# A change to a kernel

A Trainium2 kernel in Tile. Each change is traced through the code before it is run; then its result is given, and at the end why.

## The inputs

From the reference program:

~~~python
kernel_name = 'mk_conv_attn_hybrid_d2_conv_nchw96_e6d9df'
~~~

The reference program's inputs, by name, type and shape:

~~~text
x: float32 [8, 96, 64, 64]
L0_conv_norm_w: float32 [96]
L0_conv_norm_b: float32 [96]
L0_conv_in_proj_w: float32 [384, 96]
L0_conv_in_proj_b: float32 [384]
L0_conv_conv_w: float32 [192, 1, 3, 3]
L0_conv_conv_b: float32 [192]
L0_conv_x_proj_w: float32 [4, 38, 192]
L0_conv_dt_proj_w: float32 [4, 192, 6]
L0_conv_dt_proj_b: float32 [4, 192]
L0_conv_A_log: float32 [4, 192, 16]
L0_conv_Ds: float32 [4, 192]
L0_conv_out_norm_w: float32 [192]
L0_conv_out_norm_b: float32 [192]
L0_conv_out_proj_w: float32 [96, 192]
L0_conv_out_proj_b: float32 [96]
L1_attn_Wqkv: float32 [96, 288]
L1_attn_bqkv: float32 [288]
L1_attn_Wff: float32 [96, 96]
L1_attn_bff: float32 [96]
L1_ffn_W1: float32 [384, 96]
L1_ffn_b1: float32 [384]
L1_ffn_W2: float32 [96, 384]
L1_ffn_b2: float32 [96]
~~~

## The kernel

This version passes the check below. Parts that the changes do not touch are left out, as marked.

~~~python
from contextlib import ExitStack
import numpy as np
import concourse.bass as bass
import concourse.tile as tile
from concourse import mybir
from concourse._compat import with_exitstack
from concourse.masks import make_identity
F32 = mybir.dt.float32
F16 = mybir.dt.float16
BF16 = mybir.dt.bfloat16
F8 = mybir.dt.float8e5
AF = mybir.ActivationFunctionType
ALU = mybir.AluOpType
PSUM = bass.MemoryType.PSUM
DRAM = bass.MemoryType.DRAM
DIM = 96
DI = 192
NS = 16
RK = 6
KD = 4
HH = 64
L = HH * HH
F = 512
# ... lines 24 to 30 stand in the diff
    nc = tc.nc
    x, out = a["x"], a["out"]
    npair = x.shape[0] // 2
    const = ctx.enter_context(tc.tile_pool(name="const", bufs=1))
    dram = ctx.enter_context(tc.tile_pool(name="scratch", bufs=2, space=DRAM))
    def load(name, shape, dtype=F32, part=None):
        t = const.tile(shape, dtype, name=f"c_{name}")
        nc.sync.dma_start(t if part is None else t[part], a[name])
        return t
    nc.scalar.preload_act_table_set(LOGEXP)
    ident = const.tile([128, 128], F32, name="ident")
    make_identity(nc, ident)
    eps5 = const.tile([128, 1], F32, name="eps5")
    nc.vector.memset(eps5, 1e-5)
    gmat = load("gmat", [DIM, DIM])
# ... lines 46 to 75 stand in the diff
    b2q = const.tile([DIM, 1], F32, name="b2q")
    with tc.tile_pool(name="wprep", bufs=1) as wp:
        w1 = wp.tile([DIM, HID], F32, name="w1")
        nc.sync.dma_start(w1, a["w1T"])
        nc.vector.tensor_copy(w1q, w1, saturate=False)
        w2 = wp.tile([128, 3, DIM], F32, name="w2")
        nc.sync.dma_start(w2, a["w2T"])
        nc.vector.tensor_copy(w2q, w2, saturate=False)
        b1 = wp.tile([128, 3], F32, name="b1")
        nc.sync.dma_start(b1, a["b1"])
        b18 = wp.tile([128, 3], F8, name="b18")
        nc.vector.tensor_copy(b18, b1, saturate=False)
        nc.vector.tensor_copy(b1q, b18)
        b2 = wp.tile([DIM, 1], F32, name="b2")
        nc.sync.dma_start(b2, a["b2"])
        b28 = wp.tile([DIM, 1], F8, name="b28")
        nc.vector.tensor_copy(b28, b2, saturate=False)
        nc.vector.tensor_copy(b2q, b28)
    def half(T):
        return 1 if T == 2 else 0
    def front(pair, xi, zs, ybuf):
        with ExitStack() as st:
            p1 = st.enter_context(tc.tile_pool(name="p1", bufs=1))
            tmp = st.enter_context(tc.tile_pool(name="p1t", bufs=2))
            ps = st.enter_context(tc.tile_pool(name="p1ps", bufs=4, space=PSUM))
            diag = p1.tile([128, 2, 9, 128], F32, name="diag")
            for j in range(2):
                for t in range(9):
                    nc.vector.tensor_scalar(
                        diag[:, j, t, :], ident, convw[:, j, t : t + 1], None, ALU.mult
                    )
            pad = [t.rearrange("p (h w) -> p h w", w=HH + 2) for t in ybuf]
            for t in ybuf:
                nc.gpsimd.memset(t, 0.0)
            xts = []
            for b in range(2):
                xt = p1.tile([DIM, L], F32, name="xt", bufs=2)
                xts.append(xt)
                nc.sync.dma_start(xt, x[2 * pair + b])
                bst = tmp.tile([DIM, NCH, 6], F32, name="bst")
                for c in range(NCH):
                    nc.vector.bn_stats(bst[:, c, :], xt[:, bass.ts(c, F)])
                mv = tmp.tile([DIM, 2], F32, name="mv")
                nc.vector.bn_aggr(mv, bst.rearrange("p c s -> p (c s)"))
                gps = ps.tile([128, F], F32, name="gps", tag="ps")
                nc.tensor.matmul(gps[:DIM, 0:1], gmat, mv[:, 0:1], start=True, stop=True)
                gm = tmp.tile([DIM, 1], F32, name="gm")
                nc.vector.tensor_copy(gm, gps[:DIM, 0:1])
                gd = tmp.tile([DIM, 1], F32, name="gd")
                nc.vector.tensor_tensor(gd, mv[:, 0:1], gm, ALU.subtract)
                gv = tmp.tile([DIM, 1], F32, name="gv")
                nc.vector.scalar_tensor_tensor(gv, gd, gd, mv[:, 1:2], ALU.mult, ALU.add)
                vps = ps.tile([128, F], F32, name="vps", tag="ps")
                nc.tensor.matmul(vps[:DIM, 0:1], gmat, gv, start=True, stop=True)
                gr = tmp.tile([DIM, 1], F32, name="gr")
                nc.scalar.activation(gr, vps[:DIM, 0:1], AF.Ln, bias=eps5[:DIM])
                nc.scalar.activation(gr, gr, AF.Exp, scale=-0.5)
                nc.vector.tensor_scalar(xt, xt, gm, gr, ALU.subtract, ALU.mult)
                for c in range(NCH):
                    cs = bass.ts(c, F)
                    cps = ps.tile([128, F], F32, name="cps", tag="ps")
                    nc.tensor.matmul(cps[:DIM], c96, xt[:, cs], start=True, stop=True)
                    sq = tmp.tile([DIM, F], F32, name="sq")
                    nc.scalar.activation(sq, cps[:DIM], AF.Square)
                    vp = ps.tile([128, F], F32, name="vp", tag="ps")
                    nc.tensor.matmul(vp[:DIM], j96, sq, start=True, stop=True)
                    rs = tmp.tile([DIM, F], F32, name="rs")
                    nc.scalar.activation(rs, vp[:DIM], AF.Ln, bias=eps5[:DIM])
                    nc.scalar.activation(rs, rs, AF.Exp, scale=-0.5)
                    nc.vector.tensor_tensor(xt[:, cs], cps[:DIM], rs, ALU.mult)
                    nc.vector.tensor_scalar(xt[:, cs], xt[:, cs], nw, nb, ALU.mult, ALU.add)
            for b in range(2):
                xt = xts[b]
                lo = slice(64 * b, 64 * b + 64)
# ... lines 150 to 184 stand in the diff
                    pc = ps.tile([128, F], F32, name="pc", tag="ps")
                    for t in range(9):
                        dy, dx = divmod(t, 3)
                        nc.tensor.matmul(
                            pc, diag[:, half(T), t, :],
# ... lines 190 to 393 stand in the diff
            big = st.enter_context(tc.tile_pool(name="tb", bufs=1))
            tmp = st.enter_context(tc.tile_pool(name="tt", bufs=3))
            ps = st.enter_context(tc.tile_pool(name="tps", bufs=6, space=PSUM))
            psm = st.enter_context(tc.tile_pool(name="tpm", bufs=1, space=PSUM))
            def bank(name):
                return ps.tile([128, F], F32, name=name, tag="ps")
            def norm(src, dst, **kw):
                cp = bank("ncp")
                nc.tensor.matmul(cp[:DIM], c96, src, start=True, stop=True)
                sq = tmp.tile([DIM, F], F32, name="nsq")
                nc.scalar.activation(sq, cp[:DIM], AF.Square)
                vp = bank("nvp")
                nc.tensor.matmul(vp[:DIM], j96, sq, start=True, stop=True)
                rs = tmp.tile([DIM, F], F32, name="nrs")
                nc.scalar.activation(rs, vp[:DIM], AF.Ln, bias=eps5[:DIM])
                nc.scalar.activation(rs, rs, AF.Exp, scale=-0.5)
                nc.vector.tensor_tensor(dst, cp[:DIM], rs, ALU.mult, **kw)
            tn = [big.tile([DIM + 1, L], F32, name=f"tn{b}") for b in range(2)]
            for b in range(2):
                nc.gpsimd.memset(tn[b][DIM : DIM + 1], 1.0)
            pm = [psm.tile([128, F], F32, name=f"pm{b}", tag=f"pm{b}") for b in range(2)]
            nblk = L // 128
            for c in range(NCH):
                for b in range(2):
                    norm(t1[b][:, bass.ts(c, F)], tn[b][0:DIM, bass.ts(c, F)])
                for b in range(2):
                    for i in range(2 * c, 2 * c + 2):
                        pk = bank("pk")
                        for j in range(2):
                            nc.tensor.matmul(
                                pk[:, j * 2 * DIM : (j + 1) * 2 * DIM],
                                tn[b][:, bass.ts(2 * i + j, 128)], wkv, start=True, stop=True,
                            )
                        kv = tmp.tile([128, 2, 2, DIM], F32, name="kv")
# ... lines 428 to 436 left out
            for b in range(2):
# ... lines 438 to 450 left out
                hm.append(hb)
            def ffn(b, c):
                cs = bass.ts(c, F)
                pa = bank("pa")
                nc.tensor.matmul(pa[:DIM], hm[b], tn[b][:, cs], start=True, stop=True)
                t2 = tmp.tile([DIM, F], F32, name="t2")
                nc.vector.tensor_tensor(t2, t1[b][:, cs], pa[:DIM], ALU.add)
                tq = tmp.tile([DIM, F], F8, name="tq")
                norm(t2, tq, saturate=False)
                yield
                hq = tmp.tile([128, 3, F], F8, name="hq")
                for m in range(3):
                    p1 = bank("pf1")
                    nc.tensor.matmul(p1, w1q[:, bass.ts(m, 128)], tq, start=True, stop=True)
                    h16 = tmp.tile([128, F], F16, name="h16")
                    nc.scalar.activation(h16, p1, AF.Copy)
                    nc.vector.tensor_scalar(h16, h16, b1q[:, m : m + 1], 0.0, ALU.add, ALU.max)
                    nc.vector.tensor_copy(hq[:, m], h16, saturate=False)
                yield
                p2 = bank("pf2")
                for m in range(3):
                    nc.tensor.matmul(
                        p2[:DIM], w2q[:, m], hq[:, m], start=(m == 0), stop=(m == 2)
                    )
                y16 = tmp.tile([DIM, F], F16, name="y16")
                nc.scalar.activation(y16, p2[:DIM], AF.Copy)
                nc.vector.tensor_scalar(y16, y16, b2q, None, ALU.add)
                ot = tmp.tile([DIM, F], F32, name="ot")
                nc.gpsimd.tensor_tensor(ot, t2, y16, ALU.add)
                nc.sync.dma_start(out[2 * pair + b, :, cs], ot)
            going = []
            work = [(b, c) for c in range(NCH) for b in range(2)]
            for i in range(len(work) + 2):
                if i < len(work):
# ... lines 485 to 504 stand in the diff
        return np.ascontiguousarray(
            np.stack([v[:128], np.concatenate([v[128:], v[128:]])], axis=1)
        )
    d = {}
    x = np.asarray(i["x"], f)
    d["x"] = np.ascontiguousarray(x.reshape(x.shape[0], DIM, L))
    d["nw"] = np.asarray(i["L0_conv_norm_w"], f).reshape(DIM, 1)
# ... lines 512 to 548 stand in the diff
    waug = np.concatenate([wqkv, bqkv[None]], axis=0)
    d["wkv"] = np.ascontiguousarray(waug[:, DIM:])
    d["wqT"] = np.ascontiguousarray(waug[:, :DIM].T)
    d["wff"] = np.asarray(i["L1_attn_Wff"], f)
    d["bff"] = np.asarray(i["L1_attn_bff"], f).reshape(1, DIM)
    d["w1T"] = np.ascontiguousarray(np.asarray(i["L1_ffn_W1"], f).T)
    d["b1"] = np.ascontiguousarray(np.asarray(i["L1_ffn_b1"], f).reshape(3, 128).T)
    d["w2T"] = np.ascontiguousarray(
        np.asarray(i["L1_ffn_W2"], f).T.reshape(3, 128, DIM).transpose(1, 0, 2)
    )
    d["b2"] = np.asarray(i["L1_ffn_b2"], f).reshape(DIM, 1)
    e = np.arange(DIM)
    d["gmat"] = ((e[:, None] // 3 == e[None] // 3) / 3.0).astype(f)
# ... lines 562 to 585 stand in the diff
    import concourse.tile as _tile
    from concourse import mybir as _mybir
    from concourse.bass_utils import run_bass_kernel_spmd as _run
    arrays = {f"in_{n}_dram": v for n, v in _lay_out(inputs).items()}
    shape = tuple(inputs["x"].shape)
    nc = _bacc.Bacc("TRN2", target_bir_lowering=False, num_devices=1)
    aps = {}
    for n, v in arrays.items():
        t = nc.dram_tensor(n, v.shape, _mybir.dt.from_np(v.dtype), kind="ExternalInput")
        aps[n[3:-5]] = t.ap()
    o = nc.dram_tensor("out_0_dram", (shape[0], DIM, L), F32, kind="ExternalOutput")
    aps["out"] = o.ap()
    with _tile.TileContext(nc) as tc:
        vss_attn_ffn(tc, aps)
    r = _run(nc, [arrays], core_ids=[0])
    return r.results[0]["out_0_dram"].reshape(shape)
~~~

## The check

Each version is built for the chip and then run in the instruction-level simulator with its race detector on. The run must end, and the outputs must be finite and agree with the reference within bounds. A version can fail by a data race, a semaphore race, a deadlock, NaN or inf, wrong values, a read of memory that it has not written, or a refusal by the build. The simulator fills memory that was never written with NaN and refuses most reads of bytes that still belong to an earlier tile. Tile gives a tile its slot at its first write; tiles of one tag take their slots in the order in which the code first writes them, while other ready work may be reordered; a deadlock over slots is found when the kernel is built.

## Change 1, to the kernel above

~~~diff
--- before.py
+++ after.py
@@ -24,7 +24,13 @@
 NCH = L // F
 ROWS = F // HH
 HID = 384
-HG = 4
+TC = 128
+NT = L // TC
+NR = 4
+NI = 12
+SEG = TC + 1
+W6 = 6 * SEG
+HQ = TC // 4
 LOGEXP = "natural_log_exp_and_others"
 @with_exitstack
 def vss_attn_ffn(ctx: ExitStack, tc: tile.TileContext, a: dict):
@@ -46,30 +52,40 @@
     c96 = load("c96", [DIM, DIM])
     j96 = load("j96", [DIM, DIM])
     hmask = load("hmask", [DIM, DIM])
-    c192 = load("c192", [128, 6, 128])
-    j192 = load("j192", [128, 6, 128])
-    sel = load("sel", [128, 3, NS, 128], BF16)
+    c192 = load("c192", [DIM, 2, DIM])
+    j192 = load("j192", [DIM, DIM])
     nw = load("nw", [DIM, 1])
     nb = load("nb", [DIM, 1])
     winT = load("winT", [DIM, 2 * DI])
-    inb = load("inb", [128, 2, 2])
+    inb = load("inb", [128, 2])
+    inz = load("inz", [DIM, 2])
     convw = load("convw", [128, 2, 9])
     convb = load("convb", [128, 2])
     dtb = load("dtb", [128, KD, 2])
-    ds = load("ds", [128, 2, KD])
-    onw = load("onw", [128, 2])
-    onb = load("onb", [128, 2])
-    woT = load("woT", [128, 2, DIM])
+    xw = load("xw", [128, KD, 3, 76])
+    dtw = const.tile([128, KD, 3, 128], F32, name="dtw")
+    nc.sync.dma_start(dtw[64:76], a["dtw"])
+    ds = load("ds", [DIM, 2, KD])
+    onw = load("onw", [DIM, 2])
+    onb = load("onb", [DIM, 2])
+    woT = load("woT", [DIM, 2, DIM])
     outb = load("outb", [DIM, 1])
     wkv = load("wkv", [DIM + 1, 2 * DIM])
     wqT = load("wqT", [DIM, DIM + 1])
     wff = load("wff", [DIM, DIM])
     bff = load("bff", [DIM + 1, DIM], part=slice(DIM, DIM + 1))
-    amat = load("alog", [128, KD, 2, NS])
-    nc.scalar.activation(amat, amat, AF.Exp)
-    nc.vector.tensor_scalar(amat, amat, -1.0, None, ALU.mult)
-    dsum = const.tile([128, 2], F32, name="dsum")
+    dsum = const.tile([DIM, 2], F32, name="dsum")
     nc.vector.tensor_reduce(dsum, ds, mybir.AxisListType.X, ALU.add)
+    awd = dram.tile([KD, 128, NI * 128], F32, name="awd", bufs=1)
+    with tc.tile_pool(name="aprep", bufs=2) as wp:
+        amask = wp.tile([128, NI * 128], F32, name="amask", bufs=1)
+        nc.sync.dma_start(amask, a["amask"])
+        for k in range(KD):
+            aw = wp.tile([128, NI * 128], F32, name="awp")
+            nc.sync.dma_start(aw, a["alog"][k])
+            nc.scalar.activation(aw, aw, AF.Exp)
+            nc.vector.tensor_tensor(aw, aw, amask, ALU.mult)
+            nc.sync.dma_start(awd[k], aw)
     w1q = const.tile([DIM, HID], F8, name="w1q")
     w2q = const.tile([128, 3, DIM], F8, name="w2q")
     b1q = const.tile([128, 3], F32, name="b1q")
@@ -150,35 +166,31 @@
                 for c in range(NCH):
                     cs = bass.ts(c, F)
                     r0 = c * ROWS
-                    for j in range(2):
-                        pm = ps.tile([128, F], F32, name="pm", tag="ps")
+                    pm = ps.tile([128, F], F32, name="pm", tag="ps")
+                    nc.tensor.matmul(pm, winT[:, 0:128], xt[:, cs], start=True, stop=True)
+                    pl = ps.tile([128, F], F32, name="pl", tag="ps")
+                    nc.tensor.matmul(pl[lo], winT[:, 128:DI], xt[:, cs], start=True, stop=True)
+                    nc.scalar.activation(
+                        pad[b][:, r0 + 1 : r0 + 1 + ROWS, 1 : HH + 1],
+                        pm.rearrange("p (h w) -> p h w", w=HH),
+                        AF.Identity, bias=inb[:, 0:1],
+                    )
+                    nc.scalar.activation(
+                        pad[2][lo, r0 + 1 : r0 + 1 + ROWS, 1 : HH + 1],
+                        pl[lo].rearrange("p (h w) -> p h w", w=HH),
+                        AF.Identity, bias=inb[lo, 1:2],
+                    )
+                    zt = tmp.tile([DIM, 2, F], F32, name="zt")
+                    for g in range(2):
+                        pz = ps.tile([128, F], F32, name="pz", tag="ps")
                         nc.tensor.matmul(
-                            pm, winT[:, j * DI : j * DI + 128], xt[:, cs], start=True, stop=True
-                        )
-                        pl = ps.tile([128, F], F32, name="pl", tag="ps")
-                        nc.tensor.matmul(
-                            pl[lo], winT[:, j * DI + 128 : (j + 1) * DI], xt[:, cs],
+                            pz[:DIM], winT[:, DI + g * DIM : DI + (g + 1) * DIM], xt[:, cs],
                             start=True, stop=True,
                         )
-                        if j == 0:
-                            nc.scalar.activation(
-                                pad[b][:, r0 + 1 : r0 + 1 + ROWS, 1 : HH + 1],
-                                pm.rearrange("p (h w) -> p h w", w=HH),
-                                AF.Identity, bias=inb[:, 0, 0:1],
-                            )
-                            nc.scalar.activation(
-                                pad[2][lo, r0 + 1 : r0 + 1 + ROWS, 1 : HH + 1],
-                                pl[lo].rearrange("p (h w) -> p h w", w=HH),
-                                AF.Identity, bias=inb[lo, 0, 1:2],
-                            )
-                        else:
-                            zt = tmp.tile([128, 2, F], F32, name="zt")
-                            nc.scalar.activation(zt[:, 0], pm, AF.Silu, bias=inb[:, 1, 0:1])
-                            nc.scalar.activation(
-                                zt[lo, 1], pl[lo], AF.Silu, bias=inb[lo, 1, 1:2]
-                            )
-                            nc.sync.dma_start(zs[b, :, cs], zt[:, 0])
-                            nc.sync.dma_start(zs[2, lo, cs], zt[lo, 1])
+                        nc.scalar.activation(
+                            zt[:, g], pz[:DIM], AF.Silu, bias=inz[:, g : g + 1]
+                        )
+                    nc.sync.dma_start(zs[b, :, :, cs].rearrange("g p l -> p g l"), zt)
             for T in range(3):
                 for c in range(NCH):
                     r0 = c * ROWS
@@ -190,204 +202,305 @@
                             pad[T][:, r0 + dy : r0 + dy + ROWS, dx : dx + HH],
                             start=(t == 0), stop=(t == 8),
                         )
-                    silu = nc.scalar.activation(
+                    nc.scalar.activation(
                         xi[T][:, bass.ts(c, F)], pc, AF.Silu, bias=convb[:, half(T) : half(T) + 1]
                     )
-            with tc.issue_after(silu.ins):
-                nc.scalar.preload_act_table_set(LOGEXP)
-    def scan(xi, y):
+    def spread(dst, T, src, n=64):
+        if T < 2:
+            nc.sync.dma_start(dst(DI * T, 128), src)
+        else:
+            for b in range(2):
+                nc.sync.dma_start(dst(DI * b + 128, 64), src[n * b : n * b + n])
+    def prepare(xi, us, dl, du, bs, cs_):
         with ExitStack() as st:
-            wk = st.enter_context(tc.tile_pool(name="wk", bufs=2))
-            pr = st.enter_context(tc.tile_pool(name="pr", bufs=1))
-            wt = st.enter_context(tc.tile_pool(name="wt", bufs=3))
-            psb = st.enter_context(tc.tile_pool(name="psb", bufs=3, space=PSUM))
-            psc = st.enter_context(tc.tile_pool(name="psc", bufs=2, space=PSUM))
-            psy = st.enter_context(tc.tile_pool(name="psy", bufs=2, space=PSUM))
-            psm = st.enter_context(tc.tile_pool(name="psm", bufs=1, space=PSUM))
-            def view(t, k, c):
-                if k % 2 == 0:
-                    return t[:, bass.ts(c, F)].rearrange("p (h w) -> p h w", w=HH)
-                return t.rearrange("p (h w) -> p w h", w=HH)[:, bass.ts(c, ROWS), :]
-            def rows(t):
-                return t.rearrange("p (h w) -> p h w", w=HH)
+            tmp = st.enter_context(tc.tile_pool(name="p2", bufs=3))
+            ps = st.enter_context(tc.tile_pool(name="p2ps", bufs=3, space=PSUM))
+            pd = st.enter_context(tc.tile_pool(name="p2pd", bufs=4, space=PSUM))
+            for T in range(3):
+                spread(lambda o, n: us[o : o + n], T, xi[T])
+            duv = du.rearrange("k c s r i t -> k c (s r i) t")
+            for o in range(2):
+                for c in range(NCH):
+                    cs = bass.ts(c, F)
+                    if o == 0:
+                        u = [t[:, cs] for t in xi]
+                    else:
+                        u = []
+                        for T in range(3):
+                            ut = tmp.tile([128, F], F32, name=f"u{T}", bufs=2)
+                            nc.gpsimd.tensor_copy(
+                                ut.rearrange("p (w h) -> p w h", h=HH),
+                                xi[T].rearrange("p (h w) -> p w h", w=HH)[:, bass.ts(c, ROWS), :],
+                            )
+                            u.append(ut)
+                    for k in (o, o + 2):
+                        pt = ps.tile([128, F], F32, name="pt")
+                        for T in range(3):
+                            nc.tensor.matmul(
+                                pt[:76], xw[:, k, T], u[T], start=(T == 0), stop=(T == 2)
+                            )
+                        S = tmp.tile([128, F], F32, name="S")
+                        nc.scalar.activation(S[:76], pt[:76], AF.Copy)
+                        nc.sync.dma_start(bs[k, :, cs], S[0:32])
+                        nc.sync.dma_start(cs_[k, :, cs], S[32:64])
+                        for T in range(3):
+                            pq = pd.tile([128, F], F32, name="pq")
+                            nc.tensor.matmul(
+                                pq, dtw[64:76, k, T], S[64:76], start=True, stop=True
+                            )
+                            d = tmp.tile([128, F], F32, name="delta")
+                            nc.scalar.activation(
+                                d, pq, AF.Softplus, bias=dtb[:, k, half(T) : half(T) + 1]
+                            )
+                            q = tmp.tile([128, F], F32, name="du")
+                            nc.vector.tensor_tensor(q, d, u[T], ALU.mult)
+                            j = slice(c * F // TC, (c + 1) * F // TC)
+                            spread(
+                                lambda o, n: duv[k, j, o : o + n].rearrange("j p t -> p j t"),
+                                T, q.rearrange("p (j t) -> p j t", t=TC),
+                            )
+                            for i in range(4):
+                                spread(
+                                    lambda o, n: dl[k, j, i, o // 4 : (o + n) // 4]
+                                    .rearrange("j p t -> p j t"),
+                                    T, d[i::4].rearrange("p (j t) -> p j t", t=TC), 16,
+                                )
+            nc.scalar.preload_act_table_set(LOGEXP)
+    def scan(dl, du, bs, cs_, ys):
+        with ExitStack() as st:
+            st.enter_context(tc.manual_schedule())
+            one = st.enter_context(tc.tile_pool(name="s1", bufs=1))
+            wk = st.enter_context(tc.tile_pool(name="s2", bufs=2))
+            ring = st.enter_context(tc.tile_pool(name="s4", bufs=4))
+            pp = st.enter_context(tc.tile_pool(name="sps", bufs=1, space=PSUM))
+            da = [pp.tile([128, 2 * F], F32, name=f"da{i}") for i in range(3)]
+            yp = [pp.tile([128, F], F32, name=f"yp{i}") for i in range(2)]
+            cw = [one.tile([128, 8, TC], F32, name=f"cw{i}") for i in range(3)]
+            for t in da + yp:
+                nc.vector.memset(t, 0.0)
+            for t in cw:
+                nc.vector.memset(t, 0.0)
             steps = []
             for k in range(KD):
-                order = range(NCH) if k < 2 else range(NCH - 1, -1, -1)
+                order = range(NT) if k < 2 else range(NT - 1, -1, -1)
                 steps += [(k, c, i == 0) for i, c in enumerate(order)]
-            xw, dtw, S, dts, delta, du = {}, {}, {}, {}, {}, {}
-            def weights(k):
-                xw[k] = wk.tile([128, 2, 3, 128], F32, name="xw")
-                nc.sync.dma_start(xw[k], a["xw"][k])
-                dtw[k] = wk.tile([128, 3, 128], F32, name="dtw")
-                nc.sync.dma_start(dtw[k][32:44], a["dtw"][k])
-            def project(s, g):
+            N = len(steps)
+            aw, dm, bt, dut, dbu, hs, yev = {}, {}, {}, {}, {}, {}, {}
+            def load(s):
+                if s >= N:
+                    return
+                k, c, first = steps[s]
+                ts = bass.ts(c, TC)
+                if first:
+                    aw[k] = wk.tile([128, NI, 128], F32, name="aw")
+                    nc.sync.dma_start(aw[k], awd[k].rearrange("p (i m) -> p i m", m=128))
+                dm[s] = wk.tile([128, 3, TC], F32, name="dm")
+                nc.sync.dma_start(dm[s], dl[k, c].rearrange("q (p e) t -> (q p) e t", e=3))
+                bt[s] = wk.tile([128, TC], F32, name="bt")
+                for b in range(2):
+                    nc.sync.dma_start(
+                        bt[s][64 * b : 64 * b + 64],
+                        bs[k, NS * b : NS * b + NS, ts].unsqueeze(0).to_broadcast([4, NS, TC]),
+                    )
+                for m in range(8):
+                    b = m // 4
+                    nc.sync.dma_start(
+                        cw[s % 3][NS * m : NS * m + NS, m, :], cs_[k, NS * b : NS * b + NS, ts]
+                    )
+            def fetch(g):
+                if g >= 4 * N:
+                    return
+                k, c, _ = steps[g // 4]
+                dut[g] = ring.tile([128, NI, TC], F32, name="dut")
+                nc.sync.dma_start(
+                    dut[g],
+                    du[k, c, :, g % 4].rearrange("s i t -> s (i t)").unsqueeze(1)
+                    .to_broadcast([8, NS, NI * TC]),
+                )
+            def segs(t, back):
+                o = 1 if back else 0
+                return t[:, o : o + NI * SEG].rearrange("p (i u) -> p i u", u=SEG)
+            def times(t):
+                return t[:, 0 : NI * SEG].rearrange("p (i u) -> p i u", u=SEG)[:, :, 1:]
+            def drive(g):
+                if g >= 4 * N:
+                    return
+                s, r = divmod(g, 4)
+                k, c, first = steps[s]
+                back = k >= 2
+                t = wk.tile([128, NI * SEG + 1], F32, name="dbu")
+                start = segs(t, back)[:, :, TC if back else 0]
+                if first:
+                    nc.gpsimd.memset(start, 0.0)
+                else:
+                    nc.gpsimd.tensor_copy(
+                        start, times(hs[s - 1][:, :, r])[:, :, 0 if back else TC - 1]
+                    )
+                nc.gpsimd.tensor_tensor(
+                    times(t), dut.pop(g),
+                    bt[s].unsqueeze(1).to_broadcast([128, NI, TC]), ALU.mult,
+                )
+                dbu[g] = t
+            def decay(p):
+                if p >= 8 * N:
+                    return
+                s, v = divmod(p, 8)
+                r, hf = divmod(v, 2)
+                k = steps[s][0]
+                t = da[p % 3]
+                for e in range(6):
+                    ii, q = divmod(6 * hf + e, 4)
+                    lo, hi = e * SEG + 1, e * SEG + SEG
+                    cuts = [lo, F, hi] if lo < F < hi else [lo, hi]
+                    for x0, x1 in zip(cuts, cuts[1:]):
+                        nc.tensor.matmul(
+                            t[:, x0:x1], aw[k][32 * q : 32 * q + 32, 4 * ii + r, :],
+                            dm[s][32 * q : 32 * q + 32, ii, x0 - lo : x1 - lo],
+                            start=True, stop=True,
+                        )
+                e = t[:, 0:W6].rearrange("p (i u) -> p i u", u=SEG)[:, :, 1:]
+                nc.scalar.activation(e, e, AF.Exp)
+            def run(p):
+                s, v = divmod(p, 8)
+                r, hf = divmod(v, 2)
+                if v == 0:
+                    hs[s] = wk.tile([128, NI * SEG + 1, NR], F32, name="h")
+                o = 1 if steps[s][0] >= 2 else 0
+                d = slice(None, None, -1) if o else slice(None)
+                w = slice(W6 * hf + o, W6 * hf + o + W6)
+                nc.vector.tensor_tensor_scan(
+                    hs[s][:, w, r][:, d], da[p % 3][:, o : o + W6][:, d],
+                    dbu[4 * s + r][:, w][:, d], 0.0, ALU.mult, ALU.add,
+                )
+            def sums(s, f):
+                if f == 0:
+                    yev[s] = wk.tile([128, HQ, 48], F32, name="yev")
+                h = hs[s][:, 1:, :].rearrange("p (i u) r -> p i u r", u=SEG)
+                y = yp[f % 2]
+                for j in range(8):
+                    for q in range(4):
+                        t = HQ * q + 8 * f + j
+                        nc.tensor.matmul(
+                            y[32 * q : 32 * q + 8, 48 * j : 48 * j + 48]
+                            .rearrange("p (r i) -> p i r", r=NR),
+                            cw[s % 3][:, :, t], h[:, :, t, :], start=True, stop=True,
+                        )
+                nc.scalar.activation(
+                    yev[s][:, 8 * f : 8 * f + 8, :].rearrange("p j e -> p (j e)"),
+                    y[:, 0 : 8 * 48], AF.Copy,
+                )
+            def store(s):
                 k, c, _ = steps[s]
-                if g == 0:
-                    S[s] = pr.tile([128, 2, F], BF16, name="S", bufs=2)
-                pt = psm.tile([128, F], F32, name="pt", tag="m")
-                for T in range(3):
-                    nc.tensor.matmul(
-                        pt, xw[k][:, g, T, :], view(xi[T], k, c), start=(T == 0), stop=(T == 2)
-                    )
-                Sg = S[s][:, g]
-                nc.scalar.activation(Sg, pt, AF.Copy)
-                R = pr.tile([128, F], F32, name="R")
-                nc.vector.tensor_tensor(R[64:128], pt[64:128], Sg[64:128], ALU.subtract)
-                if g == 0:
-                    dts[s] = pr.tile([128, F], F32, name="dts")
-                    nc.scalar.activation(dts[s][32:44], pt[32:44], AF.Copy)
-                nc.vector.tensor_copy(Sg[64:128], R[64:128])
-                nc.gpsimd.tensor_tensor(Sg[96:128], R[96:128], Sg[96:128], ALU.subtract)
-            def step_size(s, T):
-                k, c, _ = steps[s]
-                pt = psm.tile([128, F], F32, name="ptd", tag="m")
-                nc.tensor.matmul(
-                    pt, dtw[k][32:44, T, :], dts[s][32:44], start=True, stop=True
-                )
-                bias = dtb[:, k, half(T) : half(T) + 1]
-                r = pr.tile([128, F], F32, name="r")
-                nc.scalar.activation(r, pt, AF.Relu, bias=bias)
-                e = pr.tile([128, F], F32, name="e")
-                nc.scalar.activation(e, pt, AF.Abs, bias=bias)
-                nc.scalar.activation(e, e, AF.Exp, scale=-1.0)
-                u = pr.tile([128, F], F32, name="u")
-                nc.scalar.activation(u, e, AF.Identity, bias=1.0)
-                d = pr.tile([128, F], F32, name="delta", bufs=2)
-                nc.scalar.activation(d, u, AF.Ln)
-                nc.vector.scalar_tensor_tensor(u, u, -1.0, e, ALU.add, ALU.subtract)
-                nc.gpsimd.tensor_tensor(d, d, u, ALU.subtract)
-                nc.gpsimd.tensor_tensor(d, d, r, ALU.add)
-                q = pr.tile([128, F], F32, name="du", bufs=2)
-                nc.gpsimd.tensor_tensor(rows(q), rows(d), view(xi[T], k, c), ALU.mult)
-                delta[s, T], du[s, T] = d, q
-            def feed(s, T):
-                if s >= len(steps):
-                    return []
-                k, _, first = steps[s]
-                parts = []
-                if T == 0:
-                    if first:
-                        weights(k)
-                    parts += [lambda: project(s, 0), lambda: project(s, 1)]
-                return parts + [lambda: step_size(s, T)]
-            def unit_a(s, T, n):
-                k = steps[s][0]
-                pb = psb.tile([128, F], F32, name="pb")
-                nc.tensor.matmul(pb, sel[:, T, n, :], S[s][:, 0], start=True, stop=True)
-                pc = psc.tile([128, F], F32, name="pcc")
-                nc.tensor.matmul(pc, sel[:, T, n, :], S[s][:, 1], start=True, stop=True)
-                da = wt.tile([128, F], F32, name="da")
-                nc.scalar.activation(
-                    da, delta[s, T], AF.Exp, scale=amat[:, k, half(T), n : n + 1]
-                )
-                nc.vector.tensor_tensor(pb, pb, du[s, T], ALU.mult)
-                cc = wt.tile([128, F], F32, name="cc")
-                nc.scalar.activation(cc, pc, AF.Copy)
-                return pb, da, cc
-            state = {}
-            def unit_b(s, T, n, h, ab):
-                k, c, first = steps[s]
-                pb, da, cc = ab
-                d = slice(None) if k < 2 else slice(None, None, -1)
-                init = 0.0 if first else state[T][0][:, n : n + 1]
-                hs = h[:, n % HG]
-                nc.vector.tensor_tensor_scan(hs[:, d], da[:, d], pb[:, d], init, ALU.mult, ALU.add)
-                hc = wt.tile([128, F], F32, name="hc")
-                nc.gpsimd.tensor_tensor(hc, hs, cc, ALU.mult)
-                if n % HG == HG - 1:
-                    last = F - 1 if k < 2 else 0
-                    nc.scalar.copy(state[T][1][:, n - HG + 1 : n + 1], h[:, :, last])
-                return hc
-            def unit_c(s, T, n, py, hc):
-                k, c, _ = steps[s]
-                nc.tensor.matmul(py, ident, hc, start=(n == 0), stop=(n == NS - 1))
-                if n < NS - 1:
-                    return
-                yv = view(y[T], k, c)
-                if k == 0:
-                    nc.vector.scalar_tensor_tensor(
-                        yv, view(xi[T], k, c), dsum[:, half(T) : half(T) + 1], rows(py),
-                        ALU.mult, ALU.add,
-                    )
-                else:
-                    nc.vector.tensor_tensor(yv, yv, rows(py), ALU.add)
-            units = [(s, T, n) for s in range(len(steps)) for T in range(3) for n in range(NS)]
-            hold_a, hold_b, hold_h, hold_y = {}, {}, {}, {}
-            for part in feed(0, 0):
-                part()
-            todo = []
-            for i in range(len(units) + 3):
-                if i < len(units):
-                    s, T, n = units[i]
-                    if n == 0:
-                        assert not todo
-                        todo = feed(s, T + 1) if T < 2 else feed(s + 1, 0)
-                    if todo and n % 4 == 1:
-                        todo.pop(0)()
-                    hold_a[i] = unit_a(s, T, n)
-                if 0 <= i - 1 < len(units):
-                    s, T, n = units[i - 1]
-                    if n == 0:
-                        old = state[T][1] if not steps[s][2] else None
-                        state[T] = (old, pr.tile([128, NS], F32, name=f"st{T}", bufs=2))
-                    if n % HG == 0:
-                        hold_h = wt.tile([128, HG, F], F32, name="h", bufs=2)
-                    hold_b[i - 1] = unit_b(s, T, n, hold_h, hold_a.pop(i - 1))
-                if 0 <= i - 3 < len(units):
-                    s, T, n = units[i - 3]
-                    if n == 0:
-                        hold_y = psy.tile([128, F], F32, name="py")
-                    unit_c(s, T, n, hold_y, hold_b.pop(i - 3))
-    def back(pair, y, zs, t1):
+                for q in range(4):
+                    t0 = c * TC + q * HQ
+                    nc.sync.dma_start(ys[k, :, t0 : t0 + HQ, :], yev[s][32 * q : 32 * q + 8])
+            load(0)
+            load(1)
+            for g in range(3):
+                fetch(g)
+            drive(0)
+            decay(0)
+            decay(1)
+            for s in range(N + 1):
+                for v in range(8):
+                    p = 8 * s + v
+                    if s < N:
+                        if v % 2 == 0:
+                            fetch(p // 2 + 3)
+                            drive(p // 2 + 1)
+                        decay(p + 2)
+                        run(p)
+                    if s > 0:
+                        if v in (1, 2, 4, 5):
+                            sums(s - 1, (1, 2, 4, 5).index(v))
+                        if v == 6:
+                            store(s - 1)
+                    if v == 1 and 0 < s < N:
+                        load(s + 1)
+    def back(pair, ys, us, zs, t1):
         with ExitStack() as st:
             tmp = st.enter_context(tc.tile_pool(name="bk", bufs=2))
-            psy = st.enter_context(tc.tile_pool(name="bky", bufs=4, space=PSUM))
+            psy = st.enter_context(tc.tile_pool(name="bky", bufs=2, space=PSUM))
+            psc = st.enter_context(tc.tile_pool(name="bkc", bufs=2, space=PSUM))
             psv = st.enter_context(tc.tile_pool(name="bkv", bufs=2, space=PSUM))
             pso = st.enter_context(tc.tile_pool(name="bko", bufs=2, space=PSUM))
-            def mix(m, srcs, T, ps):
-                use = {0: ((0, 0), (1, 2)), 1: ((0, 1), (2, 2)), 2: ((3, 0), (4, 1), (5, 2))}[T]
-                for i, (w, t) in enumerate(use):
-                    nc.tensor.matmul(
-                        ps, m[:, w, :], srcs[t], start=(i == 0), stop=(i == len(use) - 1)
-                    )
             for c in range(NCH):
                 cs = bass.ts(c, F)
-                zt = tmp.tile([128, 3, F], F32, name="z3")
-                nc.sync.dma_start(zt, zs[:, :, cs].rearrange("t p l -> p t l"))
-                xr = tmp.tile([DIM, 2, F], F32, name="xr")
-                nc.sync.dma_start(
-                    xr, x[2 * pair : 2 * pair + 2, :, cs].rearrange("b p l -> p b l")
-                )
-                yc, sq = [], []
-                for T in range(3):
-                    p = psy.tile([128, F], F32, name="yc")
-                    mix(c192, [y[t][:, cs] for t in range(3)], T, p)
-                    q = tmp.tile([128, F], F32, name=f"sq{T}")
-                    nc.scalar.activation(q, p, AF.Square)
-                    yc.append(p)
-                    sq.append(q)
-                g = []
-                for T in range(3):
+                for b in range(2):
+                    zt = tmp.tile([DIM, 2, F], F32, name="z3")
+                    nc.sync.dma_start(zt, zs[b, :, :, cs].rearrange("g p l -> p g l"))
+                    ut = tmp.tile([DIM, 2, F], F32, name="ut")
+                    nc.sync.dma_start(
+                        ut,
+                        us[DI * b : DI * b + DI, cs].rearrange("(g p) l -> p g l", p=DIM),
+                    )
+                    xr = tmp.tile([DIM, F], F32, name="xr")
+                    nc.sync.dma_start(xr, x[2 * pair + b, :, cs])
+                    yk = tmp.tile([128, KD, 4, DI], F32, name="yk")
+                    for k in range(KD):
+                        for e in range(4):
+                            v = ys[k, 4 * b + e]
+                            yd = yk[:, k, :, 48 * e : 48 * e + 48]
+                            if k % 2 == 0:
+                                nc.sync.dma_start(
+                                    yd, v[cs].rearrange("(p j) e -> p j e", j=4)
+                                )
+                            else:
+                                v = v.rearrange("(w g j) e -> w g j e", w=HH, j=4)
+                                for g in range(2):
+                                    nc.sync.dma_start(
+                                        yd[64 * g : 64 * g + 64], v[:, 2 * c + g]
+                                    )
+                    yt = tmp.tile([DIM, 2, F], F32, name="yt")
+                    for g in range(2):
+                        py = psy.tile([128, F], F32, name="py")
+                        for k in range(KD):
+                            for j in range(4):
+                                if k % 2 == 0:
+                                    o = py[:DIM].rearrange("p (n j) -> p n j", j=4)[:, :, j]
+                                else:
+                                    o = py[:DIM].rearrange("p (g j w) -> p g j w", g=2, j=4)[
+                                        :, :, j
+                                    ]
+                                nc.tensor.matmul(
+                                    o, yk[:, k, j, g * DIM : (g + 1) * DIM], ident,
+                                    start=(k == 0), stop=(k == KD - 1),
+                                )
+                        nc.vector.scalar_tensor_tensor(
+                            yt[:, g], ut[:, g], dsum[:, g : g + 1], py[:DIM], ALU.mult, ALU.add
+                        )
+                    yc = []
+                    sq = tmp.tile([DIM, 2, F], F32, name="sq")
+                    for g in range(2):
+                        p = psc.tile([128, F], F32, name="yc")
+                        for i in range(2):
+                            nc.tensor.matmul(
+                                p[:DIM], c192[:, i ^ g], yt[:, i], start=(i == 0), stop=(i == 1)
+                            )
+                        nc.scalar.activation(sq[:, g], p[:DIM], AF.Square)
+                        yc.append(p)
                     pv = psv.tile([128, F], F32, name="yv")
-                    mix(j192, sq, T, pv)
-                    rs = tmp.tile([128, F], F32, name="yrs")
-                    nc.scalar.activation(rs, pv, AF.Ln, bias=eps5)
+                    for g in range(2):
+                        nc.tensor.matmul(
+                            pv[:DIM], j192, sq[:, g], start=(g == 0), stop=(g == 1)
+                        )
+                    rs = tmp.tile([DIM, F], F32, name="yrs")
+                    nc.scalar.activation(rs, pv[:DIM], AF.Ln, bias=eps5[:DIM])
                     nc.scalar.activation(rs, rs, AF.Exp, scale=-0.5)
-                    gt = tmp.tile([128, F], F32, name=f"g{T}")
-                    nc.vector.tensor_tensor(gt, yc[T], rs, ALU.mult)
-                    j = half(T)
-                    nc.vector.tensor_scalar(
-                        gt, gt, onw[:, j : j + 1], onb[:, j : j + 1], ALU.mult, ALU.add
-                    )
-                    nc.gpsimd.tensor_tensor(gt, gt, zt[:, T], ALU.mult)
-                    g.append(gt)
-                for b in range(2):
-                    lo = slice(64 * b, 64 * b + 64)
                     po = pso.tile([128, F], F32, name="po")
-                    nc.tensor.matmul(po[:DIM], woT[:, 0], g[b], start=True, stop=False)
-                    nc.tensor.matmul(po[:DIM], woT[lo, 1], g[2][lo], start=False, stop=True)
+                    for g in range(2):
+                        gt = tmp.tile([DIM, F], F32, name=f"g{g}")
+                        nc.vector.scalar_tensor_tensor(
+                            gt, yc[g][:DIM], onw[:, g : g + 1], rs, ALU.mult, ALU.mult
+                        )
+                        nc.vector.scalar_tensor_tensor(
+                            gt, gt, onb[:, g : g + 1], zt[:, g], ALU.add, ALU.mult
+                        )
+                        nc.tensor.matmul(
+                            po[:DIM], woT[:, g], gt, start=(g == 0), stop=(g == 1)
+                        )
                     nc.vector.scalar_tensor_tensor(
-                        t1[b][:, cs], po[:DIM], outb, xr[:, b], ALU.add, ALU.add
+                        t1[b][:, cs], po[:DIM], outb, xr, ALU.add, ALU.add
                     )
     def tail(pair, t1):
         with ExitStack() as st:
@@ -485,20 +598,25 @@
                     going.append(ffn(*work[i]))
                 going = [g for g in going if next(g, 0) is None]
     for pair in range(npair):
-        zs = dram.tile([3, 128, L], F32, name="zs")
-        with tc.tile_pool(name="yp", bufs=1) as yp:
-            ybuf = [yp.tile([128, (HH + 2) ** 2], F32, name=f"y{T}") for T in range(3)]
-            y = [t[:, :L] for t in ybuf]
-            with tc.tile_pool(name="xip", bufs=1) as xp:
-                xi = [xp.tile([128, L], F32, name=f"xi{T}") for T in range(3)]
+        zs = dram.tile([2, 2, DIM, L], F32, name="zs")
+        us = dram.tile([2 * DI, L], F32, name="us")
+        dl = dram.tile([KD, NT, 4, DI // 2, TC], F32, name="dl")
+        du = dram.tile([KD, NT, 8, NR, NI, TC], F32, name="du")
+        bs = dram.tile([KD, 2 * NS, L], F32, name="bs")
+        cs_ = dram.tile([KD, 2 * NS, L], F32, name="cs")
+        ys = dram.tile([KD, 8, L, 48], F32, name="ys")
+        with tc.tile_pool(name="xip", bufs=1) as xp:
+            xi = [xp.tile([128, L], F32, name=f"xi{T}") for T in range(3)]
+            with tc.tile_pool(name="yp", bufs=1) as yp:
+                ybuf = [yp.tile([128, (HH + 2) ** 2], F32, name=f"y{T}") for T in range(3)]
                 front(pair, xi, zs, ybuf)
-                scan(xi, y)
-            with tc.tile_pool(name="t1p", bufs=1) as tp:
-                t1 = [tp.tile([DIM, L], F32, name=f"t1_{b}") for b in range(2)]
-                back(pair, y, zs, t1)
-                tail(pair, t1)
+            prepare(xi, us, dl, du, bs, cs_)
+        scan(dl, du, bs, cs_, ys)
+        with tc.tile_pool(name="t1p", bufs=1) as tp:
+            t1 = [tp.tile([DIM, L], F32, name=f"t1_{b}") for b in range(2)]
+            back(pair, ys, us, zs, t1)
+            tail(pair, t1)
 def _lay_out(i):
-    import ml_dtypes
     f = np.float32
     def two(v):
         v = np.asarray(v, f)
@@ -512,37 +630,43 @@
     d["nb"] = np.asarray(i["L0_conv_norm_b"], f).reshape(DIM, 1)
     d["winT"] = np.ascontiguousarray(np.asarray(i["L0_conv_in_proj_w"], f).T)
     inb = np.asarray(i["L0_conv_in_proj_b"], f)
-    d["inb"] = np.ascontiguousarray(np.stack([two(inb[:DI]), two(inb[DI:])], axis=1))
+    def cut(v):
+        v = np.asarray(v, f)
+        return np.ascontiguousarray(np.stack([v[:DIM], v[DIM:]], axis=1))
+    d["inb"], d["inz"] = two(inb[:DI]), cut(inb[DI:])
     d["convw"] = two(np.asarray(i["L0_conv_conv_w"], f).reshape(DI, 9))
     d["convb"] = two(i["L0_conv_conv_b"])
     xp = np.asarray(i["L0_conv_x_proj_w"], f)
     wd = xp[:, :RK].transpose(0, 2, 1)
     wb = xp[:, RK : RK + NS].transpose(0, 2, 1)
     wc = xp[:, RK + NS :].transpose(0, 2, 1)
-    xw = np.zeros((KD, 128, 2, 3, 128), f)
-    dtw = np.zeros((KD, 12, 3, 128), f)
+    xw = np.zeros((128, KD, 3, 76), f)
+    dtw = np.zeros((12, KD, 3, 128), f)
     dpw = np.asarray(i["L0_conv_dt_proj_w"], f).transpose(0, 2, 1)
     places = [(0, 0, slice(0, 128), slice(0, 128)), (1, 1, slice(0, 128), slice(0, 128)),
               (2, 0, slice(0, 64), slice(128, 192)), (2, 1, slice(64, 128), slice(128, 192))]
     for T, b, rows, ch in places:
-        for base in (0, 64, 96):
-            o = base + NS * b
-            xw[:, rows, 0, T, o : o + NS] = wb[:, ch]
-            xw[:, rows, 1, T, o : o + NS] = wc[:, ch]
-        o = 32 + RK * b
-        xw[:, rows, 0, T, o : o + RK] = wd[:, ch]
-        dtw[:, RK * b : RK * (b + 1), T, rows] = dpw[:, :, ch]
+        for w, o in ((wb, NS * b), (wc, 32 + NS * b), (wd, 64 + RK * b)):
+            xw[rows, :, T, o : o + w.shape[2]] = w[:, ch].transpose(1, 0, 2)
+        dtw[RK * b : RK * (b + 1), :, T, rows] = dpw[:, :, ch].transpose(1, 0, 2)
     d["xw"], d["dtw"] = xw, dtw
     d["dtb"] = np.ascontiguousarray(
         two(np.asarray(i["L0_conv_dt_proj_b"], f).T).transpose(0, 2, 1)
     )
-    d["ds"] = two(np.asarray(i["L0_conv_Ds"], f).T)
-    d["alog"] = np.ascontiguousarray(
-        two(np.asarray(i["L0_conv_A_log"], f).transpose(1, 0, 2)).transpose(0, 2, 1, 3)
-    )
-    d["onw"] = two(i["L0_conv_out_norm_w"])
-    d["onb"] = two(i["L0_conv_out_norm_b"])
-    d["woT"] = two(np.asarray(i["L0_conv_out_proj_w"], f).T)
+    d["ds"] = cut(np.asarray(i["L0_conv_Ds"], f).T)
+    al = np.asarray(i["L0_conv_A_log"], f).reshape(KD, 4, NR, 3, 4, NS)
+    alog = np.zeros((KD, 4, 2, 4, NR, 3, NR, 2, 4, NS), f)
+    amask = np.zeros((4, 2, 4, NR, 3, NR, 2, 4, NS), f)
+    for r in range(NR):
+        for b in range(2):
+            for s in range(4):
+                alog[:, :, b, s, r, :, r, b, s, :] = al[:, s, r].transpose(0, 2, 1, 3)
+                amask[:, b, s, r, :, r, b, s, :] = -1.0
+    d["alog"] = alog.reshape(KD, 128, NI * 128)
+    d["amask"] = amask.reshape(128, NI * 128)
+    d["onw"] = cut(i["L0_conv_out_norm_w"])
+    d["onb"] = cut(i["L0_conv_out_norm_b"])
+    d["woT"] = cut(np.asarray(i["L0_conv_out_proj_w"], f).T)
     d["outb"] = np.asarray(i["L0_conv_out_proj_b"], f).reshape(DIM, 1)
     wqkv = np.asarray(i["L1_attn_Wqkv"], f)
     bqkv = np.asarray(i["L1_attn_bqkv"], f)
@@ -562,24 +686,10 @@
     d["j96"] = np.full((DIM, DIM), 1.0 / DIM, f)
     d["c96"] = (np.eye(DIM) - 1.0 / DIM).astype(f)
     d["hmask"] = ((e[:, None] // 16 == e[None] // 16) * 16.0**-0.5).astype(f)
-    p = np.arange(128)
-    one = np.ones((128, 128))
-    h0, h1 = (p < 64) * 1.0, (p >= 64) * 1.0
-    j192 = np.stack(
-        [one, h0[:, None] * one, h1[:, None] * one, one * h0[None], one * h1[None],
-         np.outer(h0, h0) + np.outer(h1, h1)], axis=1) / DI
-    eye = np.eye(128)
-    same = np.stack([eye, 0 * eye, 0 * eye, 0 * eye, 0 * eye, eye], axis=1)
-    d["j192"] = np.ascontiguousarray(j192.astype(f))
-    d["c192"] = np.ascontiguousarray((same - j192).astype(f))
-    sel = np.zeros((128, 3, NS, 128), f)
-    for n in range(NS):
-        for base in (0, 64, 96):
-            sel[base + n, 0, n, :] = 1.0
-            sel[base + NS + n, 1, n, :] = 1.0
-            sel[base + n, 2, n, :64] = 1.0
-            sel[base + NS + n, 2, n, 64:] = 1.0
-    d["sel"] = sel.astype(ml_dtypes.bfloat16)
+    d["j192"] = np.full((DIM, DIM), 1.0 / DI, f)
+    d["c192"] = np.ascontiguousarray(
+        np.stack([np.eye(DIM) - 1.0 / DI, np.full((DIM, DIM), -1.0 / DI)], axis=1).astype(f)
+    )
     return d
 def kernel(**inputs):
     import concourse.bacc as _bacc
~~~

### Trace

1. The hunks, in order.
- Constants: `TC=128`, `NT=32`, `NR=4`, `NI=12`, `SEG=129`, `W6=774`, `HQ=32`.
- Const loads: 96-row layouts, `xw` [128,4,3,76], `dtw[64:76]`, DRAM `awd` built through pool `aprep`.
- `front`: the z half becomes `pz[:96]`, `zt` [96,2,512], `zs` [2,2,96,L]; the `issue_after` preload is removed.
- New `spread` and `prepare`: PSUM `pt` ×3, `pq` ×4, `AF.Softplus`, DRAM `us`, `dl`, `du`, `bs`, `cs_`.
- New `scan` under `tc.manual_schedule()`: PSUM `da0..2`, `yp0..1`; SBUF `cw`, `aw`, `dm`, `bt`, `dut`, `dbu`, `h`, `yev`.
- New `back`: `yk`, `py` filled by 16 matmuls, pools `bky`, `bkc`, `bkv`, `bko`.
- Driver: new DRAM tiles and pool nesting.
- `_lay_out`: `cut`, `alog`, `amask`, smaller `c192`/`j192`; `sel` removed.

2. Space. PSUM: `prepare` 3+4 = 7 banks; `scan` 3×2+2 = 8; `back` 2+2+2+2 = 8. SBUF in `scan`, bytes per partition: `h` 2×24784, `dbu` 2×6196, `dut` 4×6144, `aw` 2×6144, `yev` 2×6144, `cw` 3×4096, `dm` 2×1536, `bt` 2×512, total 127504. `xi` and `ybuf` are closed by then, so with the constants this is far below 208 KiB.

3. `front` and `prepare`. Is anything read unwritten? `pt[:76]` is one group (`start=(T == 0)`), `S[:76]` is copied, and the reads are `S[0:32]`, `S[32:64]`, `S[64:76]`. `dtw[64:76, k, T]` and `S[64:76]` both start at partition 64. The two `pz[:DIM]` fill both halves of `zt`. For `dl`, T=0 writes rows 0:32, T=1 rows 48:80, T=2 rows 32:48 and 80:96 from `src[16b:16b+16]`: all 96 rows. Whether the builder accepts `AF.Softplus` and the partition step `d[i::4]` on a DMA source, the Trainium skill does not say; nothing below rests on them. The removed `issue_after` was an ordering edge with no data wait.

4. Index maps of the scan. `dl[k,c,q,row]` holds channel 4·row+q; `dm` partition 32q+p, entry e holds channel 12p+4e+q, with p=(b,s,r). `alog` has partition (q,b,s,r) and free index (ii,r,b,s,n), matching `aw[k][32q:32q+32, 4*ii + r, :]` with i = 4·ii+q = 6·hf+e. `dut`, `bt` and `cw` all use partition 16·(4b+s)+n. `sums` writes column 12r+i, so `ys` entry 48s+12r+i is the channel that `du` uses. The maps agree.

5. Scan coverage. Forward, `start` writes `dbu` at 129i, `times` writes 129i+1..129i+128, and `run` reads 0..773 and 774..1547. Backward, `start` is at 129(i+1) and the reads are 1..774 and 775..1548; index 0 is not read. Columns 0, 129, …, 774 of `da` come from `nc.vector.memset(t, 0.0)` and are skipped by the matmuls and by the `[:, :, 1:]` of the Exp, so each segment restarts from `start`. The `yev` copy reads 128 partitions of `yp`, of which those outside 32q..32q+7 hold the memset zeros. Every byte read has a writer.

6. Slots. `drive(4s+4)` at v=6 reads `hs[s][:, :, 0]`, written at v=0,1. `hs[s]` takes the slot of `hs[s-2]`, last read by `sums` at v=5 of step s−1. `load(s + 1)` at v=1 reuses the slots of `dm[s-1]` and `bt[s-1]`, whose last readers were issued at v=5 and v=4 of step s−1. `cw[(s+1)%3]` differs from `cw[(s-1)%3]`, which `sums` is reading. `fetch(g+3)` reuses `dut[g-1]`, already consumed. At s=127 `load(128)` returns; s=128 runs only `sums` and `store`. No slot cycle appears.

7. `decay(0)`: hf=0, tile `da0`, banks A (columns 0..511) and B (512..1023).
- e=0: q=0, operands on partitions 0..31, columns 1:129, bank A.
- e=1: q=1, partitions 32..63, columns 130:258, bank A.
- e=2: q=2, partitions 64..95, columns 259:387, bank A.
- e=3: q=3, partitions 96..127, columns 388:512 in A and 512:516 in B.
- e=4, 5: q=0, 1, columns 517:645 and 646:774, bank B.

Each has K=32, M=128, and writes all four quadrants; the cut at `F` keeps each output in one bank. Are consecutive writes kept apart? The Trainium skill, "TensorE: Matmul & The Clock Gate", states that the operands' start partition fixes the row tile and that matmuls on distinct row groups run concurrently, starting a few nanoseconds apart, though in program order. The Trainium skill, "PSUM — Partial Sum Buffer", states that different row tiles may not use one bank at the same time, that software has to synchronise them, and that such writes raised the collision error from 4 columns up. Tile gives two TensorE instructions queue order only. No instruction and no data dependence stands between e=0 and e=1, since their columns are disjoint. This is a bank conflict that nothing orders, present in `decay(0)` and again in every call up to p=1023.

8. `sums`. The four q outputs start at partitions 0, 32, 64, 96 of one bank with full-height operands. These are column tiles on different quadrants, which the same page allows, and each is a single `start=True, stop=True` write. The copy by ScalarE is tracked on the tile `yp[f % 2]`.

9. `py` in `back`. For k=0 the four j matmuls each carry `start=(k == 0)`, write columns 4n+j, and share one bank over quadrants 0..2. Each start clears the bank's written-bits, so after j=3 only columns 4n+3 are marked. At k=1, j=0 (columns 0..63 and 256..319) the matmul adds on columns ≡ 3 mod 4 and overwrites the others; j=1..3 behave alike. After that all bits are set and k=2, 3 add correctly. Three quarters of the positions lose direction 0, with finite values. This is wrong output on every schedule.

10. Rest of `back`. `yk` is written for every k, e and both 64-partition halves; row 8c+4g+j, column w lands at (4g+j)·64+w. `yc`, `pv`, `po` are single groups in their own banks; both `yc` tiles live at once in `bkc` with 2 slots. Each VectorE instruction has at most one PSUM tensor input, and GpSimd touches SBUF only. `us` and `zs` are written in `prepare` and `front` under those names.

11. Weighing. Two faults follow from the printed lines. The row-tile bank conflict of step 7 is met at the first `decay` call, before any output exists, and the missing order does not depend on the schedule. The lost direction of step 9 is also certain but shows only at the final comparison. The forecast is a PSUM bank conflict reported by the race detector; should the detector not model row tiles, the run ends with wrong values. A pass is very unlikely either way.

Verdict before the run: it fails with a data race (chance of passing: 4 in 100).

### Result

The version failed with a data race.

~~~text
PsumBankConflict: PSUM bank conflict (core 0): PE WRITE(da0_2495) and the earlier PE WRITE(da0_2495) both use PSUM bank 0, partitions 0-31, and nothing orders them: the earlier instruction is PE instruction #509 and engine PE is only synchronized with PE instructions through #508. PSUM collision: two Tensor Engine matmuls from different row tiles (stationary operands at SBUF partitions 0 and 32, tiling mode 32x128) write the same PSUM bank quadrant (partitions 0-127 and 0-127) without ordering. The PE array runs different row tiles of one tiling mode concurrently; on trn2 this is NRT error 1004 (PSUM_COLLISION) at 4 or more fp32 columns per matmul and silently wrong sums at 1-2 columns.
Prior Instruction I-2548 :  PE Matmult wait:S[DVE_49]>=185 out=[dt.float32@da0_2495_set+1:[[1024, 128], [1, 128]]] in=[dt.float32@dm_2513_set:[[384, 32], [1, 128]], dt.float32@aw_2511_set:[[1536, 32], [1, 128]]] start_tensor_calc=True stop_tensor_calc=True tile_size=(32, 128) tile_position=(0, 0) 
Current Instruction I-2549 :  PE Matmult out=[dt.float32@da0_2495_set+130:[[1024, 128], [1, 128]]] in=[dt.float32@dm_2513_set+12288:[[384, 32], [1, 128]], dt.float32@aw_2511_set+49152:[[1536, 32], [1, 128]]] start_tensor_calc=True stop_tensor_calc=True tile_size=(32, 128) tile_position=(32, 0) 
~~~

## Trying a fix

Step 7 found it: instructions I-2548 and I-2549 are `decay(0)` with e=0 and e=1, row tiles 0 and 32, both writing bank 0 of `da0_2495`. One repair is one row tile for all q. Step 9's `py` starts need mending too: one bank clear per accumulation.

~~~diff
--- before.py
+++ after.py
@@ -293,8 +293,15 @@
                 ts = bass.ts(c, TC)
                 if first:
-                    aw[k] = wk.tile([128, NI, 128], F32, name="aw")
-                    nc.sync.dma_start(aw[k], awd[k].rearrange("p (i m) -> p i m", m=128))
-                dm[s] = wk.tile([128, 3, TC], F32, name="dm")
-                nc.sync.dma_start(dm[s], dl[k, c].rearrange("q (p e) t -> (q p) e t", e=3))
+                    aw[k] = wk.tile([32, 4, NI, 128], F32, name="aw")
+                    for q in range(4):
+                        nc.sync.dma_start(
+                            aw[k][:, q],
+                            awd[k, 32 * q : 32 * q + 32].rearrange("p (i m) -> p i m", m=128),
+                        )
+                dm[s] = wk.tile([32, 4, 3, TC], F32, name="dm")
+                for q in range(4):
+                    nc.sync.dma_start(
+                        dm[s][:, q], dl[k, c, q].rearrange("(p e) t -> p e t", e=3)
+                    )
                 bt[s] = wk.tile([128, TC], F32, name="bt")
                 for b in range(2):
@@ -355,6 +362,6 @@
                     for x0, x1 in zip(cuts, cuts[1:]):
                         nc.tensor.matmul(
-                            t[:, x0:x1], aw[k][32 * q : 32 * q + 32, 4 * ii + r, :],
-                            dm[s][32 * q : 32 * q + 32, ii, x0 - lo : x1 - lo],
+                            t[:, x0:x1], aw[k][:, q, 4 * ii + r, :],
+                            dm[s][:, q, ii, x0 - lo : x1 - lo],
                             start=True, stop=True,
                         )
@@ -465,5 +472,5 @@
                                 nc.tensor.matmul(
                                     o, yk[:, k, j, g * DIM : (g + 1) * DIM], ident,
-                                    start=(k == 0), stop=(k == KD - 1),
+                                    start=(k == 0 and j == 0), stop=(k == KD - 1),
                                 )
                         nc.vector.scalar_tensor_tensor(
~~~

Every `decay` matmul now reads partitions 0..31, so all writes to a bank come from one row tile in queue order, with the same products. `aw` grows to 2×24576 bytes and `dm` to 2×6144; the scan total becomes about 173600, which fits beside the constants. In `py` one start clears the bank, and the other k=0 writes overwrite. The risk is a later fault in `scan` or `back` that the early stop hid. Chance of passing: 77 in 100.

The patched version stopped with an error in the simulator.

~~~text
RuntimeError: I-34090: start=False matmul into py_34076 outside an open accumulation group in that PSUM bank (none started, already stopped, or the data belongs to another group): missing start=True?
~~~

### A second try, on top of the first

The run shows the row-tile conflict gone: it passed through `scan` into `back`. The first try cured the clearing of `py` but fell short at the other end of the group. Tiles and instructions share one running number, so after `py_34076` the 16 matmuls of the first `py` are 34077 to 34092. I-34090 is the fourteenth, k=3 and j=1. The one before it, k=3 and j=0, carries `stop=(k == KD - 1)` and closes the bank's only group, which k=0, j=0 opened. With a separate start per j, each j had its own stop; with one start, that stop comes three matmuls too early. The repair must leave the group open until k=3, j=3. The starts must stay single, because a second start would clear the written-bits of the other columns.

~~~diff
--- before.py
+++ after.py
@@ -472,5 +472,6 @@
                                 nc.tensor.matmul(
                                     o, yk[:, k, j, g * DIM : (g + 1) * DIM], ident,
-                                    start=(k == 0 and j == 0), stop=(k == KD - 1),
+                                    start=(k == 0 and j == 0),
+                                    stop=(k == KD - 1 and j == 3),
                                 )
                         nc.vector.scalar_tensor_tensor(
~~~

Each `py` now has one group: opened by its first matmul, closed by its sixteenth, with nothing else in its bank. The thirteen matmuls up to k=3, j=0 were already accepted with one start, so the last three should be too. The other groups in `back` are plain pairs with their own start and stop. What remains is the final comparison, where an index slip in `ys`, `yk` or the scan would first show; the recounted maps agree. Chance of passing: 88 in 100.

The patched version passed the check.

The run confirms that the patched version, with one row tile for every `decay` matmul and one group per `py`, ends with outputs in bounds; it was not run on a chip. The patch cures both faults. In exchange, `aw` and `dm` take four times the bytes per partition. The second try says that with a separate start per j each j had its own stop. The flags were written so, but the error message speaks of the open group of a bank, and no run shows that the simulator would have accepted those starts with these stops. The `py` start was tested only together with the `decay` edits.

## Why change 1 failed

The Trainium skill, "PSUM — Partial Sum Buffer", gives the rule: different row tiles of one tiling mode must not write one bank quadrant unsynchronised. From 4 fp32 columns up trn2 raises error 1004, so these writes, most of them 128 columns wide, would harm a chip run too. Before the change each PSUM tile of `scan` took its matmuls from one partition range: all rows in `project`, `unit_a` and `unit_c`, or the single K=12 matmul of `step_size`.

The second fault has two halves. A start clears the written-bits of the whole bank in the quadrants written, so interleaved column sets whose accumulations are open at once in the same quadrants of one bank cannot each have a start; one start, on the first matmul, serves. In this kernel the simulator also refuses a `start=False` matmul into a bank whose group has already stopped, so here the stop belongs on the last matmul. The same page says that the stop flag has no observable effect on the chip; there only the start matters.

The trace in hindsight. Step 7 decided it and named the reported pair, e=0 and e=1 of `decay(0)`.

Step 2 is false in "total 127504": the listed terms 49568 + 12392 + 24576 + 3×12288 + 3072 + 1024 sum to 127496.

Step 3 left builder acceptance open. The kernel was built and simulated, so `AF.Softplus`, `d[i::4]` and `manual_schedule` were accepted, and the patched version, which keeps all three, passed. The doubt of step 11 is settled: the detector models row tiles.

The index maps of step 4 hold, as does the coverage of step 5. The wrong values of step 9 were never run, since the patches changed that start before `back` was first reached. Step 9 looked only at the starts; the stop on k=3, j=0 showed itself in the first try. Step 11 is therefore unsupported where it says that this fault shows only at the final comparison: the simulator checks open groups, and the stop flags that it refused in the first try were those of the change, so it may have refused the unpatched `py` before any comparison.

To carry over. Where a change packs matmuls whose operands start at different 32-partition offsets into one PSUM tile, list row tile against bank for the matmuls that no wait separates. Disjoint columns and TensorE queue order do not protect two row tiles of one tiling mode that write one bank quadrant. Where interleaved column sets accumulate in the same quadrants of one bank, put one start on the first matmul and one stop on the last.
